# A change to a kernel

A Trainium2 kernel in raw Bass. Each change is traced through the code before it is run; then its result is given, and at the end why.

## The inputs

From the reference program:

~~~python
kernel_name = 'mk_seq_postln_d1_jaxref_r8_f2b1ae'
~~~

The reference program's inputs, by name, type and shape:

~~~text
L0_attn_hidden_states: float32 [2, 512, 512]
L0_attn_w_in: float32 [1284, 512]
L0_attn_conv_w: float32 [768, 4]
L0_attn_conv_b: float32 [768]
L0_attn_A_log: float32 [4]
L0_attn_D: float32 [4]
L0_attn_dt_bias: float32 [4]
L0_attn_w_out: float32 [512, 512]
L0_attn_ln1_w: float32 [512]
L0_attn_ln2_w: float32 [512]
L0_attn_gate_w: float32 [1792, 512]
L0_attn_up_w: float32 [1792, 512]
L0_attn_down_w: float32 [512, 1792]
L0_ffn_w_gate: float32 [1376, 512]
L0_ffn_w_up: float32 [1376, 512]
L0_ffn_w_down: float32 [512, 1376]
~~~

## The kernel

This version passes the check below. Parts that the changes do not touch are left out, as marked.

~~~python
from contextlib import ExitStack
import numpy as np
import concourse.bass as bass
from concourse import mybir
F32 = mybir.dt.float32
F32R = mybir.dt.float32r
BF16 = mybir.dt.bfloat16
ALU = mybir.AluOpType
ACT = mybir.ActivationFunctionType
P = 128
NB, L, D = 2, 512, 512
KD = D // P
NC = L // P
NT = NB * NC
H = 4
NX = 2 + H
NZ = H
TAPS = 4
FM = 1792 // P
I = 1376
FF = -(-I // P)
NIN = (NX + NZ) // 2
EPS = 1e-5
RAW = 2 * KD * P
MASKED = -3.0e38
DN_FIRST = 9
def build_schedule():
    steps, loads = [], []
    def load(kind, *which):
        loads.append((kind, *which))
        return ("load", len(loads) - 1)
    def scan_parts(b):
        parts = []
        for r in range(NC + 2):
            state = [("state", b, r - 1)] if 1 <= r <= NC else []
            enter = [("chunk", b, r)] if r < NC else []
            norm = [("norm2", b, r - 2)] if r >= 2 else []
            decay = [("decay", b, r)] if r < NC else []
            if r + 1 < NC:
                decay.append(("until", b, r + 1))
            leave = [("outproj", b, r - 1)] if 1 <= r <= NC else []
            turn = [("turn2", b, r - 2)] if r >= 2 else []
            parts += [([], state + enter, norm), (decay, turn + leave, [])]
        return parts
    steps += [("norm1", t) for t in range(NC)]
    steps += [("turn1", 0), ("turn1", 1), ("prepare",), ("turn1", 2), ("turn1", 3), load("in", 0)]
    steps += [("norm1", 4), ("norm1", 5), ("dt", 0), load("in", 1), ("norm1", 6), ("norm1", 7), ("dtturn", 0)]
    steps.append(load("in", 2))
    parts = scan_parts(0)
    for j in range(NX + NZ):
        before, after, last = parts.pop(0) if j >= NX + NZ - 2 else ([], [], [])
        steps += before + [("inproj", 0, j)]
        if j in (0, 2):
            steps.append(load("in", 3 + j // 2))
        if j == 4:
            steps.append(("until", 0, 0))
        if 3 <= j < 3 + NC:
            steps.append(("turn1", NC + j - 3))
        if j in (5, 6):
            steps.append(load("out", j - 5))
        if j == NX + NZ - 2:
            steps.append(("dt", 1))
        if j == NX + NZ - 1:
            steps.append(("dtturn", 1))
        steps += after + [("conv", 0, j)] + last
    sums = [("sumgu", f) for f in range(FF)] + [("sumdn", p) for p in range(FF // 2 + 1)]
    for j in range(NX + NZ):
        before, after, last = parts.pop(0)
        steps += before + [("inproj", 1, j)] + after + [("conv", 1, j)] + last
        if j % 2 == 1 and j < NX + NZ - 2:
            steps.append(load(*sums.pop(0)))
        if j >= NX + NZ - 2:
            steps.append(load("gu", 0, j - (NX + NZ - 2)))
        if j == NX:
            steps.append(("until", 1, 0))
    assert not parts
    parts = scan_parts(1)
    steps += sum(parts.pop(0), [])
    for f in range(FM):
        before, after, last = parts.pop(0) if parts else ([], [], [])
        steps.append(load("gu", 0, f + 2) if f + 2 < FM else load("dn", 0, f + 2 - FM))
        steps += before + [("gateup", 0, f)] + after + last
        if sums:
            steps.append(load(*sums.pop(0)))
        if f >= FM - 2:
            steps.append(("act", 0, f + 2 - FM))
    steps.append(("scales",))
    tern = [("qgu", f) for f in range(FF)] + [("qdn", p) for p in range(FF // 2 + 1)]
    for f in range(FM):
        if f % 2 == 0:
            p = f // 2 + 2
            steps.append(load("dn", 0, p) if p < FM // 2 else load("gu", 1, p - FM // 2))
        if f + 2 < FM:
            steps.append(("act", 0, f + 2))
        steps.append(("down", 0, f))
        if f % 2 == 1:
            steps.append(load(*tern.pop(0)))
    between = [("ln1", 0), ("ln1", 1), ("ln1x", 0), ("ln1", 2), ("ln1x", 1), ("ln1t", 0), ("ln1", 3), ("ln1x", 2),
               ("ln1t", 1), ("ln1x", 3), ("ln1t", 2), ("ln1t", 3)]
    for f in range(FM):
        steps.append(load("gu", 1, f + 2) if f + 2 < FM else load("dn", 1, f + 2 - FM))
        steps.append(("gateup", 1, f))
        if f == 0:
            steps += between[:4]
            between = between[4:]
        elif between:
            steps += between[:2]
            between = between[2:]
        if f >= FM - 2:
            steps.append(("act", 1, f + 2 - FM))
        if f % 2 == 1:
            steps.append(load(*tern.pop(0)))
    for f in range(FM):
        if f % 2 == 0 and f // 2 + 2 < FM // 2:
            steps.append(load("dn", 1, f // 2 + 2))
        if f + 2 < FM:
            steps.append(("act", 1, f + 2))
        steps.append(("down", 1, f))
        if f in (1, FM - 3, FM - 2):
            steps.append(load(*tern.pop(0)))
    between = [("ln1", 4), ("ln1", 5), ("ln1x", 4), ("ln1", 6), ("ln1x", 5), ("ln1t", 4), ("ln1", 7), ("ln1x", 6),
               ("ln1t", 5), ("ln1x", 7), ("ln1t", 6), ("ln1t", 7)]
    for b in range(NB):
# ... lines 124 to 138 left out
SCHEDULE, LOADS = build_schedule()
RAW_SLOTS = 3
WST_SLOTS = 3
ACT_SLOTS = 4
IN_ON_DVE = 2
INPROJ = [n for n, w in enumerate(LOADS) if w[0] == "in"]
SPLITS = [n for n, w in enumerate(LOADS) if w[0] in ("out", "gu", "dn")]
STREAMED = [n for n in SPLITS if LOADS[n][0] in ("gu", "dn")]
def psum_jobs():
    a, b = [], []
    for s in SCHEDULE:
        kind, at = s[0], s[1:]
        if kind == "dt":
            a.append(("dt", *at))
        elif kind == "inproj":
            a.append(("in", *at))
        elif kind == "gateup":
            a += [("g", *at), ("u", *at)]
        elif kind == "ffn":
            a += [("fg", *at), ("fu", *at)]
        elif kind in ("turn1", "ln1t", "scales", "dtturn"):
            b.append((kind, *at))
        elif kind == "chunk":
# ... lines 162 to 164 left out
        elif kind in ("outproj", "turn2", "ffndown"):
            b.append((kind, *at))
        elif kind == "down" and at[1] == 0:
            b += [("down", at[0], c) for c in range(NC)]
    return {j: n for n, j in enumerate(a)}, {j: n for n, j in enumerate(b)}
JOB_A, JOB_B = psum_jobs()
def layer_kernel(nc, hidden, w_in, w_dt, conv_w, conv_b, a_log, d_skip, dt_bias, w_out, ln1_w, ln2_w,
                 w_gu, w_dn, f_gu, f_dn, out):
    with ExitStack() as ctx:
        def sb(name, shape, dt=F32, scope=ctx):
            return scope.enter_context(nc.sbuf_tensor(name, shape, dt))
        def sem(name):
            return ctx.enter_context(nc.semaphore(name))
# ... lines 178 to 189 left out
        dtb_sb = sb("dtb_sb", [P, H])
        convw_sb = sb("convw_sb", [P, NX, TAPS])
        convb_sb = sb("convb_sb", [P, NX])
        minus_half = sb("minus_half", [P, 1])
        sq = sb("sq", [P, 2 * NT])
# ... lines 195 to 209 left out
        win_l = sb("win_l", [P, NIN, RAW], F32R, first)
        xbc0 = sb("xbc0", [P, NX, L], F32, first)
        sz0 = sb("sz0", [P, NZ, L], F32, first)
        first.close()
# ... lines 214 to 256 left out
        xbc, sz = (xbc0, xbc1), (sz0, sz1)
        psA = ctx.enter_context(nc.psum_tensor("psA", [P, 4, 512], F32))
        psB = ctx.enter_context(nc.psum_tensor("psB", [P, 4, 512], F32))
# ... lines 260 to 265 left out
        low_ready = sem("low_ready")
# ... lines 267 to 290 left out
        xbc_ready = sem("xbc_ready")
# ... lines 292 to 311 left out
        def bank_a(job):
            return psA[:, JOB_A[job] % 4, :]
        def bank_b(job):
            return psB[:, JOB_B[job] % 4, :]
        def freed_a(job):
            return a_free[JOB_A[job] % 4], JOB_A[job] // 4 + 1
        def freed_b(job):
            return b_free[JOB_B[job] % 4], JOB_B[job] // 4 + 1
        def heads(tile):
            return tile.rearrange("p (h q) -> p h q", h=H)
        def chunk(c):
            return slice(c * P, (c + 1) * P)
        def load_number(*load):
            return LOADS.index(load)
        def split_count(*load):
            return SPLITS.index(load_number(*load)) + 1
        def in_split(i):
            return (in_low_ready, i + 1) if i < IN_ON_DVE else (in_low_late, i + 1 - IN_ON_DVE)
        def ternary_down(f):
            return q_dn[:, f, :] if f < DN_FIRST else q_dn_end[:, f - DN_FIRST, :]
        def streamed(*load):
            return slot_parts(STREAMED.index(load_number(*load)) % WST_SLOTS)
        def slot_parts(slot):
            tile = wst[:, slot] if slot < WST_SLOTS - 1 else wst_end[:]
            return tile[:, 0, :], tile[:, 1, :]
        def raw_arrived(eng, n):
            eng.wait_ge(raw_loaded[n % RAW_SLOTS], 16 * (n // RAW_SLOTS + 1))
        def split_parts(n):
            kind, *at = LOADS[n]
            if kind == "in":
                return win_h[:, at[0], :], win_l[:, at[0], :]
            if kind == "out":
                return wout_h[:, at[0], :], wout_l[:, at[0], :]
            return slot_parts(STREAMED.index(n) % WST_SLOTS)
        def down_used(n):
            b, f = divmod(n, FM)
            if f == FM - 1:
                return b_done, JOB_B[("down", b, NC - 1)] + 1
            return act_free, (FM - 1) * b + f + 1
        def streamed_used(i):
            kind, b, f = LOADS[STREAMED[i]]
            return (a_done, JOB_A[("u", b, f)] + 1) if kind == "gu" else down_used(FM * b + 2 * f + 1)
        TERN = [n for n, w in enumerate(LOADS) if w[0] in ("qgu", "qdn")]
        SUMS = [n for n, w in enumerate(LOADS) if w[0] in ("sumgu", "sumdn")]
        TURNS = [s for s in SCHEDULE if s[0] in ("turn1", "turn2", "ln1t")]
        NORMS = [s for s in SCHEDULE if s[0] in ("norm1", "outproj", "ln1", "ln2")]
        N_CONST = 16 * 6
        def norm_number(step):
            return NORMS.index(step)
        def tile_of(step):
            return step[1] if len(step) == 2 else NC * step[1] + step[2]
        def raw_used(n):
            if n in SPLITS:
                return low_ready, SPLITS.index(n) + 1
            if n in INPROJ:
                return in_split(INPROJ.index(n))
            if n in TERN:
                return tern_ready, TERN.index(n) + 1
            return sum_ready, sum(sum_parts(m) for m in SUMS[:SUMS.index(n) + 1])
        def sum_parts(n):
            return 2 if LOADS[n][0] == "sumgu" else down_width(LOADS[n][1]) // D
        def down_width(p):
            return RAW if 2 * p + 1 < FF else D
# ... lines 375 to 377 left out
            def load_x(t):
                sp.dma_start(x[:, t, :], hidden[t]).then_inc(x_loaded[t], 16)
# ... lines 380 to 409 left out
        def _(pool):
            chain = [0]
            def link(ins):
                chain[0] += 1
                ins.then_inc(pool_chain, 1)
                pool.wait_ge(pool_chain, chain[0])
            def reciprocal_deviation(step, mean_square, factor):
                i = norm_number(step)
                link(nc.gpsimd.tensor_scalar(var[:, i:i + 1], mean_square, factor, EPS, ALU.mult, ALU.add))
                nc.gpsimd.tensor_tensor(rstd[:, i:i + 1], var[:, i:i + 1], minus_half[:], ALU.pow)\
                    .then_inc(rstd_ready, 1)
# ... lines 421 to 437 left out
            def prepare():
                pool.wait_ge(consts_loaded, N_CONST)
                pool.wait_ge(wdt_ready, 2)
                nc.gpsimd.tensor_tensor(wdt[:, :, H:2 * H], wdt_raw[:], wdt[:, :, 0:H].bitcast(F32), ALU.subtract)\
                    .then_inc(wdt_ready, 1)
                nc.gpsimd.tensor_tensor(heads(diag_d[:]), ident[:].bitcast(F32).unsqueeze(1).to_broadcast([P, H, P]),
                                        dskip_sb[:].unsqueeze(2).to_broadcast([P, H, P]), ALU.mult)\
                    .then_inc(diag_ready, 1)
            def low_part_of_input(n):
                high, low = split_parts(n)
                pool.wait_ge(in_high_ready, INPROJ.index(n) + 1)
                raw_arrived(pool, n)
                nc.gpsimd.tensor_tensor(low, raw[:, n % RAW_SLOTS, :], high.bitcast(F32), ALU.subtract)\
                    .then_inc(in_low_late, 1)
            def up_to_query(t):
                b, c = t // NC, t % NC
                pool.wait_ge(dt_ready, b + 1)
                if t >= 1:
                    last = ((t - 1) // NC, (t - 1) % NC)
                    pool.wait_ge(b_done, JOB_B[("csb" if last[1] > 0 else "seg", *last)] + 1)
                for to, part in ((until_h, adt_h), (until_l, adt_l)):
                    nc.gpsimd.tensor_tensor(
                        heads(to[:]), tri[:].unsqueeze(1).to_broadcast([P, H, P]),
                        part[:, b, H * c:H * c + H].bitcast(F32).unsqueeze(2).to_broadcast([P, H, P]),
                        ALU.mult).then_inc(until_ready, 1)
            for step in SCHEDULE:
                kind, at = step[0], step[1:]
                if kind == "load" and at[0] in SPLITS:
                    n = at[0]
                    high, low = split_parts(n)
                    pool.wait_ge(high_ready, SPLITS.index(n) + 1)
                    raw_arrived(pool, n)
                    if n in STREAMED and STREAMED.index(n) >= WST_SLOTS:
                        pool.wait_ge(*streamed_used(STREAMED.index(n) - WST_SLOTS))
                    nc.gpsimd.tensor_tensor(low, raw[:, n % RAW_SLOTS, :], high.bitcast(F32), ALU.subtract)\
                        .then_inc(low_ready, 1)
                elif kind == "norm1":
                    pool.wait_ge(sq_ready, at[0] + 1)
                    reciprocal_deviation(step, sq[:, at[0]:at[0] + 1], 1.0 / D)
                elif kind == "prepare":
                    prepare()
                elif kind == "load" and at[0] in INPROJ[IN_ON_DVE:]:
                    low_part_of_input(at[0])
                elif kind == "until":
                    up_to_query(tile_of(step))
                elif kind == "decay":
                    b, c = at
                    t = NC * b + c
                    if c < NC - 1:
# ... lines 487 to 489 left out
                        if i >= 1:
                            before = (b, c - 1) if c else (b - 1, NC - 2)
                            pool.wait_ge(b_done, JOB_B[("st", *before)] + 1)
                        nc.gpsimd.tensor_tensor(heads(xs[:]), xnbn[:, 0:P].unsqueeze(1).to_broadcast([P, H, P]),
                                                wend[:, t % 2, :].unsqueeze(2).to_broadcast([P, H, P]), ALU.mult)\
                            .then_inc(xs_ready, 1)
                    if c > 0:
                        i = (NC - 1) * b + c - 1
                        pool.wait_ge(*freed_b(("csb", b, c)))
                        pool.wait_ge(xbc_ready, NX * (b + 1))
                        nc.gpsimd.tensor_tensor(heads(ecs[:]), heads(ecs[:]), xbc[b][:, 2:NX, chunk(c)], ALU.mult)\
                            .then_inc(cs_scaled, 1)
                    pool.wait_ge(*freed_b(("cb", b, c)))
                    pool.wait_ge(diag_ready, 1)
                    nc.gpsimd.tensor_tensor(decay[:], decay[:], diag_d[:], ALU.add).then_inc(att_ready, 1)
                elif kind == "outproj":
                    t = tile_of(step)
                    i = NT + t
                    pool.wait_ge(sq_ready, i + 1)
                    reciprocal_deviation(step, sq[:, i:i + 1], 1.0 / D)
                    pool.wait_ge(*freed_b(step))
                    nc.gpsimd.tensor_tensor(x[:, t, :], x[:, t, :], nrm[:, t % 2, :], ALU.add).then_inc(u_ready, 1)
                elif kind in ("ln1", "ln2"):
                    t = tile_of(step)
                    i = t if kind == "ln1" else NT + t
                    pool.wait_ge(bn_ready, i + 1)
                    reciprocal_deviation(step, mv[:, i, 1:2], 1.0)
                elif kind == "inter":
                    b, f = at
                    n = FF * b + f
                    pool.wait_ge(inth_ready, n + 1)
                    pool.wait_ge(*freed_a(("fu", b, f)))
                    nc.gpsimd.tensor_tensor(int_l[:, f, :], prod_t[:, n % 2, :], int_h[:, f, :].bitcast(F32),
                                            ALU.subtract).then_inc(int_ready, 1)
        @block.scalar
        def _(s):
            def prepare():
                s.wait_ge(consts_loaded, N_CONST)
                s.wait_ge(wdt_ready, 1)
                nc.scalar.activation(wdt[:, :, 0:H], wdt_raw[:], ACT.Copy).then_inc(wdt_ready, 1)
                nc.scalar.activation(aneg[:], alog_sb[:], ACT.Exp).then_inc(aexp_ready, 1)
            def conv_silu(b, j):
                s.wait_ge(*freed_a(("in", b, j)))
                nc.scalar.activation(xbc[b][:, j, :], xbc[b][:, j, :], ACT.Silu).then_inc(xbc_ready, 1)
            sums = 0
            for step in SCHEDULE:
                kind, at = step[0], step[1:]
                if kind == "load" and at[0] in INPROJ + SPLITS:
                    n = at[0]
                    high, _ = split_parts(n)
                    raw_arrived(s, n)
                    if n in STREAMED and STREAMED.index(n) >= WST_SLOTS:
                        s.wait_ge(*streamed_used(STREAMED.index(n) - WST_SLOTS))
                    nc.scalar.activation(high, raw[:, n % RAW_SLOTS, :], ACT.Copy)\
                        .then_inc(in_high_ready if n in INPROJ else high_ready, 1)
                elif kind == "load" and LOADS[at[0]][0] in ("sumgu", "sumdn"):
                    n = at[0]
                    what, f = LOADS[n]
                    raw_arrived(s, n)
                    if what == "sumgu":
                        parts = [(slice(0, RAW // 2), f), (slice(RAW // 2, RAW), FF + f)]
                    else:
                        wide = down_width(f)
                        parts = [(slice(k, k + D), None) for k in range(0, wide, D)]
                    for cols, col in parts:
                        if col is None:
                            col = 2 * FF + sums
                            sums += 1
                        nc.scalar.activation(raw[:, n % RAW_SLOTS, cols], raw[:, n % RAW_SLOTS, cols], ACT.Abs,
                                             accum_out=absum[:, col:col + 1]).then_inc(sum_ready, 1)
                elif kind == "norm1":
                    t = at[0]
                    s.wait_ge(x_loaded[t], 16)
                    nc.scalar.activation(xn[:, t, :], x[:, t, :], ACT.Square, accum_out=sq[:, t:t + 1])\
                        .then_inc(sq_ready, 1)
                elif kind == "prepare":
                    prepare()
                elif kind in ("turn1", "turn2", "ln1t"):
                    t = tile_of(step)
                    s.wait_ge(b_done, JOB_B[step] + 1)
                    nc.scalar.activation(xT_h[:, :, chunk(t)], bank_b(step).rearrange("p (k q) -> p k q", k=KD),
                                         ACT.Copy).then_inc(xTh_ready, 1)
                elif kind == "dt":
                    b = at[0]
                    s.wait_ge(a_done, JOB_A[("dt", b)] + 1)
                    nc.scalar.activation(nrm[0:2 * H, b, :], bank_a(("dt", b))[0:2 * H, :], ACT.Copy)\
                        .then_inc(freed_a(("dt", b))[0], 1)
                elif kind == "dtturn":
                    b = at[0]
                    s.wait_ge(dte_in, b + 1)
                    nc.scalar.activation(dtw[:, 2, :], dtw[:, 1, :], ACT.Exp).then_inc(dte_out, 1)
                    s.wait_ge(dtl_in, b + 1)
                    nc.scalar.activation(dtw[:, 4, :], dtw[:, 3, :], ACT.Ln).then_inc(dtl_out, 1)
                elif kind == "inproj":
                    b, j = at
                    job = ("in", b, j)
                    s.wait_ge(a_done, JOB_A[job] + 1)
                    if j < NX:
                        nc.scalar.activation(xbc[b][:, j, :], bank_a(job), ACT.Identity, bias=convb_sb[:, j:j + 1],
                                             scale=convw_sb[:, j, TAPS - 1:TAPS]).then_inc(conv_begun, 1)
                    else:
                        sem_free, _ = freed_a(job)
                        nc.scalar.activation(sz[b][:, j - NX, :], bank_a(job), ACT.Silu).then_inc(sem_free, 1)
                    if 1 <= j <= NX:
                        conv_silu(b, j - 1)
                elif kind == "chunk":
                    b, c = at
                    t = NC * b + c
                    s.wait_ge(b_done, JOB_B[("xb", b, c)] + 1)
                    if t >= 1:
                        s.wait_ge(b_done, JOB_B[("y", (t - 1) // NC, (t - 1) % NC)] + 1)
                    nc.scalar.activation(xnbn[:], bank_b(("xb", b, c))[:, 0:2 * P], ACT.Copy)\
                        .then_inc(freed_b(("xb", b, c))[0], 1)
                    s.wait_ge(b_done, JOB_B[("seg", b, c)] + 1)
                    nc.scalar.activation(decay[:], bank_b(("seg", b, c)), ACT.Exp)\
                        .then_inc(freed_b(("seg", b, c))[0], 1)
                    if c > 0:
                        job = ("csb", b, c)
                        s.wait_ge(b_done, JOB_B[job] + 1)
                        nc.scalar.activation(gend[:, t % 2, :], heads(bank_b(job))[:, :, P - 1], ACT.Exp)\
                            .then_inc(gend_ready, 1)
                        s.wait_ge(gend_ready, (NC - 1) * b + c)
                        nc.scalar.activation(ecs[:], bank_b(job), ACT.Exp).then_inc(freed_b(job)[0], 1)
                elif kind == "state":
                    t = tile_of(step)
                    s.wait_ge(*freed_b(("y", *at)))
                    if t >= 1:
                        s.wait_ge(sq_ready, NT + t)
                    nc.scalar.activation(yt_h[:], yt[:], ACT.Copy).then_inc(yth_done, 1)
                elif kind == "outproj":
                    t = tile_of(step)
                    s.wait_ge(*freed_b(step))
                    nc.scalar.activation(yt_h[:], nrm[:, t % 2, :], ACT.Square,
                                         accum_out=sq[:, NT + t:NT + t + 1]).then_inc(sq_ready, 1)
                elif kind == "gateup":
                    b, f = at
                    n = FM * b + f
                    job = ("g", b, f)
                    s.wait_ge(a_done, JOB_A[job] + 1)
                    if n >= 2:
                        s.wait_ge(*freed_a(("u", (n - 2) // FM, (n - 2) % FM)))
                    nc.scalar.activation(silu_t[:, n % 2, :], bank_a(job), ACT.Silu).then_inc(freed_a(job)[0], 1)
                elif kind == "act":
                    b, f = at
                    n = FM * b + f
                    s.wait_ge(*freed_a(("u", b, f)))
                    if n >= ACT_SLOTS:
                        s.wait_ge(*down_used(n - ACT_SLOTS))
                    nc.scalar.activation(act_hl[:, n % ACT_SLOTS, 0, :], act[:, f, :], ACT.Copy).then_inc(acth_ready, 1)
                elif kind == "ffn":
# ... lines 640 to 645 left out
                    if n >= 2:
                        s.wait_ge(*freed_a(("fu", (n - 2) // FF, (n - 2) % FF)))
                    nc.scalar.activation(gate_t[:, n % 2, :], bank_a(job), ACT.Copy).then_inc(freed_a(job)[0], 1)
                elif kind == "inter":
                    b, f = at
                    n = FF * b + f
                    s.wait_ge(*freed_a(("fu", b, f)))
                    nc.scalar.activation(int_h[:, f, :], prod_t[:, n % 2, :], ACT.Copy).then_inc(inth_ready, 1)
        @block.vector
        def _(v):
            chain = [0]
            def link(ins):
                chain[0] += 1
                ins.then_inc(dve_chain, 1)
                v.wait_ge(dve_chain, chain[0])
            def turned(step):
                n = TURNS.index(step)
                t = tile_of(step)
                v.wait_ge(xTh_ready, n + 1)
                nc.vector.tensor_tensor(xT_l[:, :, chunk(t)], bank_b(step).rearrange("p (k q) -> p k q", k=KD),
                                        xT_h[:, :, chunk(t)].bitcast(F32), ALU.subtract)\
                    .then_inc(freed_b(step)[0], 1)
            def statistics(t, i):
                link(nc.vector.bn_stats(bn6[:, i % 2, :], x[:, t, :]))
                nc.vector.bn_aggr(mv[:, i, :], bn6[:, i % 2, :]).then_inc(bn_ready, 1)
            for step in SCHEDULE:
                kind, at = step[0], step[1:]
                if kind == "norm1":
                    t = at[0]
                    v.wait_ge(rstd_ready, norm_number(step) + 1)
# ... lines 676 to 678 left out
                    nc.vector.scalar_tensor_tensor(out=xn[:, t, :], in0=x[:, t, :],
                                                   scalar=rstd[:, norm_number(step):norm_number(step) + 1],
                                                   in1=ln1_sb[:], op0=ALU.mult, op1=ALU.mult).then_inc(nrm_ready, 1)
                elif kind in ("turn1", "turn2", "ln1t"):
                    turned(step)
                elif kind == "load" and at[0] in INPROJ[:IN_ON_DVE]:
                    n = at[0]
                    high, low = split_parts(n)
                    v.wait_ge(in_high_ready, INPROJ.index(n) + 1)
                    raw_arrived(v, n)
                    nc.vector.tensor_tensor(low, raw[:, n % RAW_SLOTS, :], high.bitcast(F32), ALU.subtract)\
                        .then_inc(in_low_ready, 1)
                elif kind == "dtturn":
                    b = at[0]
                    v.wait_ge(b_done, JOB_B[step] + 1)
                    v.wait_ge(aexp_ready, 1)
                    by_chunk = "p (c h) -> p c h"
                    chunks_heads = [P, NC, H]
                    parts = bank_b(step)[:, 0:2 * NC * H].rearrange("p (c a h) -> p c a h", a=2, h=H)
                    before_bias = dtw[:, 7, :].rearrange(by_chunk, h=H)
                    link(nc.vector.tensor_tensor(before_bias, parts[:, :, 0, :],
# ... lines 700 to 722 left out
                elif kind == "conv" and at[1] < NX:
# ... lines 724 to 727 left out
                    for back in range(1, TAPS):
# ... lines 729 to 732 left out
                        if back < TAPS - 1:
                            link(add)
                    add.then_inc(freed_a(job)[0], 1)
                elif kind == "decay":
                    b, c = at
# ... lines 738 to 754 left out
                elif kind == "state":
                    b, c = at
                    t = NC * b + c
                    if c < NC - 1:
# ... lines 759 to 762 left out
                        else:
                            v.wait_ge(gend_ready, (NC - 1) * b + c)
                            v.wait_ge(*freed_b(("st", b, c - 1)))
                            for h in range(H):
                                last = nc.vector.scalar_tensor_tensor(
                                    out=state[:, c % 2, chunk(h)], in0=state[:, (c - 1) % 2, chunk(h)],
                                    scalar=gend[:, t % 2, h:h + 1], in1=bank_b(job_s)[:, chunk(h)],
                                    op0=ALU.mult, op1=ALU.add)
                        last.then_inc(freed_b(job_s)[0], 1)
                    job = ("y", b, c)
                    v.wait_ge(b_done, JOB_B[job] + 1)
                    v.wait_ge(*freed_a(("in", b, NX + NZ - 1)))
                    if t >= 1:
                        v.wait_ge(yth_done, t)
# ... lines 777 to 780 left out
                elif kind == "outproj":
                    t = tile_of(step)
                    v.wait_ge(b_done, JOB_B[step] + 1)
                    before = ("dtturn", t) if t < 2 else ("turn2", (t - 2) // NC, (t - 2) % NC)
                    v.wait_ge(b_done, JOB_B[before] + 1)
                    nc.vector.tensor_tensor(nrm[:, t % 2, :], bank_b(step), x[:, t, :], ALU.add)\
                        .then_inc(freed_b(step)[0], 1)
# ... lines 788 to 796 left out
                elif kind == "gateup":
                    b, f = at
                    v.wait_ge(*freed_a(("g", b, f)))
                    job = ("u", b, f)
                    v.wait_ge(a_done, JOB_A[job] + 1)
                    nc.vector.tensor_tensor(act[:, f, :], silu_t[:, (FM * b + f) % 2, :], bank_a(job), ALU.mult)\
                        .then_inc(freed_a(job)[0], 1)
                elif kind == "act":
                    b, f = at
# ... lines 806 to 825 left out
                elif kind == "load" and LOADS[at[0]][0] in ("qgu", "qdn"):
# ... lines 827 to 831 left out
                    if what == "qdn" and 2 * f + 1 >= DN_FIRST:
                        v.wait_ge(actl_ready, NB * FM)
                    if what == "qgu":
                        parts = [(slice(0, RAW // 2), 0, q_gu[:, f, 0:RAW // 2]),
# ... lines 836 to 841 left out
                    for i, (cols, w, to) in enumerate(parts):
# ... lines 843 to 845 left out
                        if i < len(parts) - 1:
                            link(last)
                    last.then_inc(tern_ready, 1)
                elif kind == "ln1":
                    t = at[0]
                    job = ("down", t // NC, t % NC)
                    v.wait_ge(b_done, JOB_B[job] + 1)
                    v.wait_ge(u_ready, t + 1)
                    nc.vector.tensor_tensor(x[:, t, :], bank_b(job), x[:, t, :], ALU.add).then_inc(freed_b(job)[0], 1)
                    v.wait_ge(*freed_b(job))
                    statistics(t, t)
# ... lines 857 to 862 left out
                elif kind == "ffn":
                    b, f = at
                    n = FF * b + f
                    v.wait_ge(*freed_a(("fg", b, f)))
                    job = ("fu", b, f)
                    v.wait_ge(a_done, JOB_A[job] + 1)
                    if n >= 2:
                        v.wait_ge(int_ready, n - 1)
                    nc.vector.tensor_tensor(prod_t[:, n % 2, :], gate_t[:, n % 2, :], bank_a(job), ALU.mult)\
                        .then_inc(freed_a(job)[0], 1)
                elif kind == "ffndown":
                    t = tile_of(step)
# ... lines 875 to 888 left out
        def _(pe):
            def open_a(job):
                if JOB_A[job] >= 4:
                    pe.wait_ge(a_free[JOB_A[job] % 4], JOB_A[job] // 4)
                return bank_a(job)
            def open_b(job):
                if JOB_B[job] >= 4:
                    pe.wait_ge(b_free[JOB_B[job] % 4], JOB_B[job] // 4)
                return bank_b(job)
            def split_product(ps, parts, low_weights):
                for i, (sh, _, mh, ml) in enumerate(parts):
                    nc.tensor.matmul(ps, sh, mh, start=i == 0, stop=False)
                    nc.tensor.matmul(ps, sh, ml, start=False, stop=False)
                if low_weights:
                    pe.wait_ge(*low_weights)
                for i, (_, sl, mh, _) in enumerate(parts):
                    done = nc.tensor.matmul(ps, sl, mh, start=False, stop=i == len(parts) - 1)
                return done
            def turn(step, tile):
                ps = open_b(step)
                for k in range(KD):
                    done = nc.tensor.transpose(ps[:, chunk(k)], tile[:, chunk(k)], ident[:].bitcast(F32))
                done.then_inc(b_done, 1)
            def seq(tile, k, b):
                return tile[:, k, b * L:(b + 1) * L]
            pe.wait_ge(consts_ready, 1)
            for step in SCHEDULE:
                kind, at = step[0], step[1:]
                if kind == "turn1":
                    pe.wait_ge(nrm_ready, at[0] + 1)
                    turn(step, xn[:, at[0], :])
# ... lines 920 to 923 left out
                elif kind == "ln1t":
                    pe.wait_ge(ln1_ready, at[0] + 1)
                    turn(step, x[:, at[0], :])
                elif kind == "dt":
                    b = at[0]
                    for c in range(NC):
                        pe.wait_ge(*freed_b(("turn1", NC * b + c)))
                    pe.wait_ge(wdt_ready, 3)
                    ps = open_a(("dt", b))
                    for k in range(KD):
                        nc.tensor.matmul(ps, wdt[:, k, :], seq(xT_h, k, b), start=k == 0, stop=False)
                        done = nc.tensor.matmul(ps, wdt[:, k, :], seq(xT_l, k, b), start=False, stop=k == KD - 1)
                    done.then_inc(a_done, 1)
                elif kind == "dtturn":
                    b = at[0]
                    pe.wait_ge(*freed_a(("dt", b)))
                    ps = open_b(step)
                    for c in range(NC):
                        done = nc.tensor.transpose(ps[:, 2 * H * c:2 * H * (c + 1)], nrm[0:2 * H, b, chunk(c)],
                                                   ident[0:2 * H, 0:2 * H].bitcast(F32))
                    done.then_inc(b_done, 1)
                elif kind == "inproj":
                    b, j = at
                    for c in range(NC if j == 0 else 0):
                        pe.wait_ge(*freed_b(("turn1", NC * b + c)))
                    pe.wait_ge(in_high_ready, j // 2 + 1)
                    ps = open_a(("in", b, j))
                    cols = [slice(2 * P * k + P * (j % 2), 2 * P * k + P * (j % 2) + P) for k in range(KD)]
                    split_product(ps, [(win_h[:, j // 2, cols[k]], win_l[:, j // 2, cols[k]], seq(xT_h, k, b),
                                        seq(xT_l, k, b)) for k in range(KD)], in_split(j // 2)).then_inc(a_done, 1)
                elif kind == "chunk":
                    b, c = at
                    pe.wait_ge(xbc_ready, NX * (b + 1))
                    ps = open_b(("xb", b, c))
                    nc.tensor.transpose(ps[:, 0:P], xbc[b][:, 0, chunk(c)], ident[:].bitcast(F32))
                    nc.tensor.transpose(ps[:, P:2 * P], xbc[b][:, 1, chunk(c)], ident[:].bitcast(F32)).then_inc(b_done, 1)
                    ps = open_b(("cb", b, c))
                    nc.tensor.matmul(heads(ps), xbc[b][:, 1, chunk(c)], xbc[b][:, 2:NX, chunk(c)], start=True,
                                     stop=True).then_inc(b_done, 1)
                    pe.wait_ge(until_ready, 2 * (NC * b + c + 1))
                    ps = open_b(("seg", b, c))
                    nc.tensor.matmul(ps, strict[:], until_h[:], start=True, stop=False)
                    nc.tensor.matmul(ps, strict[:], until_l[:], start=False, stop=False)
                    nc.tensor.matmul(heads(ps), ident[:], maskneg[:].unsqueeze(1).to_broadcast([P, H, P]), start=False,
                                     stop=True).then_inc(b_done, 1)
                    if c > 0:
                        ps = open_b(("csb", b, c))
                        nc.tensor.matmul(ps, ones[:].to_broadcast([P, P]), until_h[:], start=True, stop=False)
                        nc.tensor.matmul(ps, ones[:].to_broadcast([P, P]), until_l[:], start=False, stop=True)\
                            .then_inc(b_done, 1)
                elif kind == "state":
# ... lines 975 to 977 left out
                    if c < NC - 1:
                        pe.wait_ge(xs_ready, (NC - 1) * b + c + 1)
                        ps = open_b(("st", b, c))
                        nc.tensor.matmul(ps, xnbn[:, P:2 * P], xs[:], start=True, stop=True).then_inc(b_done, 1)
                    ps = open_b(("y", b, c))
                    if c > 0:
                        pe.wait_ge(*freed_b(("st", b, c - 1)))
                        pe.wait_ge(cs_scaled, (NC - 1) * b + c)
                        for h in range(H):
                            nc.tensor.matmul(ps[:, chunk(h)], state[:, (c - 1) % 2, chunk(h)],
                                             ecs[:, chunk(h)], start=h == 0, stop=False)
                    pe.wait_ge(att_ready, t + 1)
                    done = nc.tensor.matmul(ps, xnbn[:, 0:P], decay[:], start=c == 0, stop=True)
                    done.then_inc(b_done, 1)
                elif kind == "outproj":
                    t = tile_of(step)
                    pe.wait_ge(y_ready, t + 1)
                    pe.wait_ge(low_ready, split_count("out", 1))
                    ps = open_b(step)
                    w = [slice(D * (h % 2), D * (h % 2) + D) for h in range(H)]
                    split_product(ps, [(yt_h[:, chunk(h)], yt_l[:, chunk(h)], wout_h[:, h // 2, w[h]],
                                        wout_l[:, h // 2, w[h]]) for h in range(H)], None).then_inc(b_done, 1)
                elif kind == "gateup":
                    b, f = at
                    pe.wait_ge(high_ready, split_count("gu", b, f))
                    for c in range(NC):
                        pe.wait_ge(*freed_b(("turn2", b, c)))
                    high, low = streamed("gu", b, f)
                    for half, job in enumerate((("g", b, f), ("u", b, f))):
                        ps = open_a(job)
                        cols = [slice((half * KD + k) * P, (half * KD + k + 1) * P) for k in range(KD)]
                        done = split_product(ps, [(high[:, cols[k]], low[:, cols[k]], seq(xT_h, k, b),
                                                   seq(xT_l, k, b)) for k in range(KD)],
                                             (low_ready, split_count("gu", b, f)) if half == 0 else None)
                        done.then_inc(a_done, 1)
                elif kind == "down":
                    b, f = at
                    n = FM * b + f
                    pe.wait_ge(high_ready, split_count("dn", b, f // 2))
                    pe.wait_ge(actl_ready, n + 1)
                    high, low = streamed("dn", b, f // 2)
                    cols = slice(D * (f % 2), D * (f % 2) + D)
                    act_high = [act_hl[:, n % ACT_SLOTS, 0, chunk(c)] for c in range(NC)]
                    act_low = [act_hl[:, n % ACT_SLOTS, 1, chunk(c)] for c in range(NC)]
                    for c in range(NC):
                        ps = open_b(("down", b, c)) if f == 0 else bank_b(("down", b, c))
                        nc.tensor.matmul(ps, act_high[c], high[:, cols], start=f == 0, stop=False)
                        nc.tensor.matmul(ps, act_low[c], high[:, cols], start=False, stop=False)
                    pe.wait_ge(low_ready, split_count("dn", b, f // 2))
                    for c in range(NC):
                        done = nc.tensor.matmul(bank_b(("down", b, c)), act_high[c], low[:, cols], start=False,
                                                stop=f == FM - 1)
                        if f == FM - 1:
                            done.then_inc(b_done, 1)
                        elif c == NC - 1:
                            done.then_inc(act_free, 1)
                elif kind == "scales":
                    pe.wait_ge(*raw_used(SUMS[-1]))
                    ps = open_b(step)
                    nc.tensor.matmul(ps[:, 0:3 * FF], ones[:].bitcast(F32).to_broadcast([P, P]), absum[:, 0:3 * FF], start=True, stop=True)\
                        .then_inc(b_done, 1)
                elif kind == "ffn":
                    b, f = at
                    pe.wait_ge(tern_ready, [LOADS[n] for n in TERN].index(("qgu", f)) + 1)
                    for c in range(NC):
                        pe.wait_ge(*freed_b(("ln1t", NC * b + c)))
                    for half, job in enumerate((("fg", b, f), ("fu", b, f))):
                        ps = open_a(job)
                        for k in range(KD):
                            w = q_gu[:, f, (half * KD + k) * P:(half * KD + k + 1) * P]
                            nc.tensor.matmul(ps, w, seq(xT_h, k, b), start=k == 0, stop=False)
                            done = nc.tensor.matmul(ps, w, seq(xT_l, k, b), start=False, stop=k == KD - 1)
                        done.then_inc(a_done, 1)
                elif kind == "ffndown":
                    b, c = at
                    ps = open_b(step)
                    pe.wait_ge(tern_ready, len(TERN))
                    for f in range(FF):
                        pe.wait_ge(int_ready, FF * b + f + 1)
                        nc.tensor.matmul(ps, int_h[:, f, chunk(c)], ternary_down(f), start=f == 0, stop=False)
                        done = nc.tensor.matmul(ps, int_l[:, f, chunk(c)], ternary_down(f), start=False,
                                                stop=f == FF - 1)
                    done.then_inc(b_done, 1)
def _columns(w, per):
    n_out, n_in = w.shape
    a = w.reshape(n_out // (per * P), per * P, n_in // P, P)
    return np.ascontiguousarray(a.transpose(0, 3, 2, 1)).reshape(n_out // (per * P), P, -1)
def _gate_up(gate, up):
    return np.ascontiguousarray(np.concatenate([_columns(gate, 1), _columns(up, 1)], axis=2))
def _down(w):
    n_out, n_in = w.shape
    a = w.T.reshape(n_in // (2 * P), 2, P, n_out)
    return np.ascontiguousarray(a.transpose(0, 2, 1, 3)).reshape(n_in // (2 * P), P, 2 * n_out)
def kernel(**inputs):
# ... lines 1072 to 1074 left out
    w_in = a["w_in"]
    order = np.concatenate([w_in[D:D + NX * P], w_in[0:D]])
    w_dt = w_in[D + NX * P:].T.reshape(KD, P, H).transpose(1, 0, 2).reshape(P, KD * H)
    def padded(w, axis, tiles):
        pad = [(0, 0), (0, 0)]
        pad[axis] = (0, tiles * P - w.shape[axis])
        return np.pad(w, pad)
    arrays = {
        "hidden": a["hidden_states"].reshape(NT, P, D),
        "w_in_t": _columns(order, 2),
        "w_dt": np.ascontiguousarray(w_dt),
        "conv_w": np.ascontiguousarray(a["conv_w"].reshape(NX, P, TAPS).transpose(1, 0, 2)),
        "conv_b": np.ascontiguousarray(a["conv_b"].reshape(NX, P).T),
        "a_log": a["A_log"].reshape(1, H),
        "d_skip": a["D"].reshape(1, H),
# ... lines 1090 to 1098 left out
    arrays = {k: np.ascontiguousarray(v) for k, v in arrays.items()}
    nc = bacc.Bacc("TRN2", target_bir_lowering=False, num_devices=1)
    args = [nc.dram_tensor(f"in_{k}", v.shape, mybir.dt.from_np(v.dtype), kind="ExternalInput").ap()
            for k, v in arrays.items()]
    out = nc.dram_tensor("out", (NT, P, D), F32, kind="ExternalOutput").ap()
# ... lines 1104 to 1107 left out
~~~

## The check

Each version is built for the chip and then run in the instruction-level simulator with its race detector on. The run must end, and the outputs must be finite and agree with the reference within bounds. A version can fail by a data race, a semaphore race, a deadlock, NaN or inf, wrong values, a read of memory that it has not written, or a refusal by the build. The simulator fills memory that was never written with NaN and refuses most reads of bytes that still belong to an earlier tile.

## Change 1, to the kernel above

~~~diff
--- before.py
+++ after.py
@@ -44,18 +44,22 @@
         return parts
     steps += [("norm1", t) for t in range(NC)]
     steps += [("turn1", 0), ("turn1", 1), ("prepare",), ("turn1", 2), ("turn1", 3), load("in", 0)]
-    steps += [("norm1", 4), ("norm1", 5), ("dt", 0), load("in", 1), ("norm1", 6), ("norm1", 7), ("dtturn", 0)]
+    steps += [("norm1", 4), ("norm1", 5), ("dt", 0), load("in", 1), ("norm1", 6), ("norm1", 7)]
     steps.append(load("in", 2))
     parts = scan_parts(0)
     for j in range(NX + NZ):
         before, after, last = parts.pop(0) if j >= NX + NZ - 2 else ([], [], [])
         steps += before + [("inproj", 0, j)]
+        if 1 <= j <= NX:
+            steps.append(("silu", 0, j - 1))
+        if j == 0:
+            steps.append(("dtturn", 0))
         if j in (0, 2):
             steps.append(load("in", 3 + j // 2))
         if j == 4:
             steps.append(("until", 0, 0))
-        if 3 <= j < 3 + NC:
-            steps.append(("turn1", NC + j - 3))
+        if 1 <= j <= NC:
+            steps.append(("turn1", NC + j - 1))
         if j in (5, 6):
             steps.append(load("out", j - 5))
         if j == NX + NZ - 2:
@@ -66,8 +70,12 @@
     sums = [("sumgu", f) for f in range(FF)] + [("sumdn", p) for p in range(FF // 2 + 1)]
     for j in range(NX + NZ):
         before, after, last = parts.pop(0)
-        steps += before + [("inproj", 1, j)] + after + [("conv", 1, j)] + last
-        if j % 2 == 1 and j < NX + NZ - 2:
+        steps += before + [("inproj", 1, j)] + after + last
+        if j % 2 == 1:
+            steps += [("conv", 1, j - 1), ("conv", 1, j)]
+        elif 2 <= j <= NX:
+            steps += [("silu", 1, j - 2), ("silu", 1, j - 1)]
+        if j % 2 == 1 and j < NX + NZ - 2 or j == 0:
             steps.append(load(*sums.pop(0)))
         if j >= NX + NZ - 2:
             steps.append(load("gu", 0, j - (NX + NZ - 2)))
@@ -78,13 +86,14 @@
     steps += sum(parts.pop(0), [])
     for f in range(FM):
         before, after, last = parts.pop(0) if parts else ([], [], [])
+        if f == FM - 1:
+            steps.append(("scales",))
         steps.append(load("gu", 0, f + 2) if f + 2 < FM else load("dn", 0, f + 2 - FM))
         steps += before + [("gateup", 0, f)] + after + last
         if sums:
             steps.append(load(*sums.pop(0)))
         if f >= FM - 2:
             steps.append(("act", 0, f + 2 - FM))
-    steps.append(("scales",))
     tern = [("qgu", f) for f in range(FF)] + [("qdn", p) for p in range(FF // 2 + 1)]
     for f in range(FM):
         if f % 2 == 0:
@@ -528,9 +537,6 @@
                 s.wait_ge(wdt_ready, 1)
                 nc.scalar.activation(wdt[:, :, 0:H], wdt_raw[:], ACT.Copy).then_inc(wdt_ready, 1)
                 nc.scalar.activation(aneg[:], alog_sb[:], ACT.Exp).then_inc(aexp_ready, 1)
-            def conv_silu(b, j):
-                s.wait_ge(*freed_a(("in", b, j)))
-                nc.scalar.activation(xbc[b][:, j, :], xbc[b][:, j, :], ACT.Silu).then_inc(xbc_ready, 1)
             sums = 0
             for step in SCHEDULE:
                 kind, at = step[0], step[1:]
@@ -590,8 +596,10 @@
                     else:
                         sem_free, _ = freed_a(job)
                         nc.scalar.activation(sz[b][:, j - NX, :], bank_a(job), ACT.Silu).then_inc(sem_free, 1)
-                    if 1 <= j <= NX:
-                        conv_silu(b, j - 1)
+                elif kind == "silu":
+                    b, j = at
+                    s.wait_ge(*freed_a(("in", b, j)))
+                    nc.scalar.activation(xbc[b][:, j, :], xbc[b][:, j, :], ACT.Silu).then_inc(xbc_ready, 1)
                 elif kind == "chunk":
                     b, c = at
                     t = NC * b + c
@@ -1022,11 +1030,10 @@
                     for c in range(NC):
                         ps = open_b(("down", b, c)) if f == 0 else bank_b(("down", b, c))
                         nc.tensor.matmul(ps, act_high[c], high[:, cols], start=f == 0, stop=False)
-                        nc.tensor.matmul(ps, act_low[c], high[:, cols], start=False, stop=False)
-                    pe.wait_ge(low_ready, split_count("dn", b, f // 2))
-                    for c in range(NC):
-                        done = nc.tensor.matmul(bank_b(("down", b, c)), act_high[c], low[:, cols], start=False,
-                                                stop=f == FM - 1)
+                        if c == 0:
+                            pe.wait_ge(low_ready, split_count("dn", b, f // 2))
+                        nc.tensor.matmul(ps, act_high[c], low[:, cols], start=False, stop=False)
+                        done = nc.tensor.matmul(ps, act_low[c], high[:, cols], start=False, stop=f == FM - 1)
                         if f == FM - 1:
                             done.then_inc(b_done, 1)
                         elif c == NC - 1:
~~~

### Trace

1. Hunks in the diff's order.
- `("dtturn", 0)` moves from before `load("in", 2)` to just after `("inproj", 0, 0)`. It touches `nrm`, `dtw`, a psB bank and `dte_in`/`dte_out`.
- For b=0, `("silu", 0, j-1)` steps appear at j=1..6, and `("turn1", 4..7)` moves from j=3..6 to j=1..4 (`xT_h`, `xT_l`, psB).
- For b=1, conv steps are paired at odd j and silu steps at j=2,4,6. One more sum load sits at j=0 (`raw`, `absum`, `LOADS`).
- `("scales",)` moves ahead of gateup(0,13).
- In the scalar engine, `conv_silu` becomes the `silu` branch (`xbc`, `xbc_ready`).
- In PE `down`, the low pass merges into the single loop over c (psB, `b_done`, `act_free`).

2. Does the later dtturn(0) renumber psB? Old order: turn1 0..3 = jobs 0..3, dtturn(0) = 4, turn1 4..7 = 5..8. New order: dtturn at j=0 and turn1(4) at j=1, so the numbers are the same. turn1(7) is job 8, bank 0, and `open_b` waits `b_free[0] >= 2`, which needs the DVE's dtturn(0) release. On DVE that step stands at j=0, ahead of turn1(7) at j=4.

3. Can dtturn(0) block after inproj(0,0)? On PE, inproj(0,0) waits `in_high_ready >= 1` and `in_low_ready >= 1`. Both come from `load("in", 0)`, which ACT and DVE reach before dtturn. Then PE waits `freed_a(("dt", 0))` = `a_free[0] >= 1`, incremented by ACT in the dt step. ACT meets inproj(0,0) before dtturn's `s.wait_ge(dte_in, 1)`, and that inproj wait needs only PE's `a_done`. The next increment of `a_free[0]` belongs to job 4 = in(0,3), which PE opens later, so no other increment meets the wait. The Pool's `dt_ready >= 1` is first needed by `until(0,0)` at j=4, after DVE's step.

4. Are the bytes in `nrm[0:8, 0, :]` intact until the later transpose? The printed next writer is DVE outproj(0,0), with `before = ("dtturn", t)` and a wait on its `b_done`. It runs in b=1, j=1. That wait covers the move.

5. Do earlier turn1 steps hit `xT` in use? turn1(4..7) writes columns 512..1023. inproj(0,j) reads `seq(xT_h, k, 0)`, columns 0..511, so the ranges are disjoint. Their `xn` inputs are guarded by `pe.wait_ge(nrm_ready, at[0] + 1)`, and norm1 4..7 all precede. `TURNS` keeps its order, so `xTh_ready` `n + 1` still names the same turn.

6. silu for b=0. At j=1 the sequence is inproj(0,1), silu(0,0), then conv(0,1); conv(0,0) was scheduled at j=0. ACT order of conv_begun and Silu matches the old call inside inproj. The last is j=6, silu(0,5). Count: 6 increments, so `xbc_ready >= 6` at chunk(0,0) (j=8) is met.

7. psA numbering for b=1: dt0=0, in(0,0..8)=1..9, dt1=10, in(0,9)=11, in(1,j)=12+j. Does pairing the convs starve PE?
- in(1,3)=15 needs in(0,9), freed by ACT.
- in(1,4)=16 needs job 12, conv(1,0), now scheduled at j=1.
- in(1,5) needs conv(1,1), also j=1. in(1,6) and in(1,7) need conv(1,2) and conv(1,3) at j=3. in(1,8) and in(1,9) need conv(1,4) and conv(1,5) at j=5.

Every wait points to an earlier schedule step. What stands before conv(1,0) on DVE now is state(0,0), decay(0,1) and outproj(0,0). The printed waits of state and outproj need `freed_a(("in", 0, 9))`, y and outproj `b_done`, none of which needs conv(1,·). The body of decay on DVE is left out, but its schedule inputs are chunk(0,1) products.

8. silu for b=1: j=2 gives 0,1; j=4 gives 2,3; j=6 gives 4,5. At j=2, ACT waits `freed_a(("in",1,0))` = `a_free[0] >= 4` and `freed_a(("in",1,1))` = `a_free[1] >= 4`. These are DVE conv(1,0) and conv(1,1) releases, which need `conv_begun` from inproj(1,0) and (1,1), earlier on ACT. The in-place Silu on `xbc[1]` therefore starts after DVE's last add completes. Total `xbc_ready` is 12 before chunk(1,0), which comes after j=9. Could early b=1 silus satisfy the `>= 6` wait wrongly? ACT issues them after all six of b=0, and its queue is strict FIFO, so the first six are b=0's.

9. Conv order on DVE stays 0..5 per b, so a `conv_begun` count per j still matches; the wait itself is among the left-out lines 724 to 727. Steps ("conv", 1, 6..9) match no branch because of `at[1] < NX`.

10. Loads. There are 11 + 6 = 17 sums. In b=1 they go at j=0,1,3,5,7, that is 5. The 12 others go at f=0..11. `scales` sits at the head of f=13, so all 17 precede it. Its wait is `raw_used(SUMS[-1])`: sums of 2 per sumgu = 22, plus 2·5+1 = 11 for sumdn, total 33 increments and 33 = 3·FF columns of `absum`. All are written before the matmul. ACT produces the last at f=11, before anything depending on PE's scales step.

11. Is the raw ring still sound under the new `LOADS` order? sumgu(0) is load 7, slot 1, after in(4) = load 4. `raw_arrived`, `raw_used` and `load_number` are computed from `LOADS`, so each count follows. In place Abs on `raw` is followed by `sum_ready`, the count that `raw_used` returns. SP's own wait is left out. `STREAMED` contains only gu and dn in unchanged order, so weight slots do not shift. Would `absum` at j=0 meet an aliased buffer? The allocation is left out; win and xbc0 stay in use past j=1 as well, where the first write used to be.

12. scales' psB number: scan_parts(1) has 12 parts, one popped ahead and 11 at f=0..10, so the last turn2 is at f=10. gateup and act take no psB bank. scales keeps its number, just ahead of down(0,0..3). PE waits there for ACT sums and a bank freed by DVE's earlier turn; gateup(0,13) follows. DVE's scales body is left out; its result is wanted by qgu loads later.

13. `down`. Per c the order is high·high with `start=f == 0`, low weights, then act_low·high with `stop=f == FM - 1`. Is low read before ready? At c=0 the `low_ready` wait precedes the first low matmul, and it covers c=1..3 on PE's in-order matmuls. Four groups lie in four separate banks (consecutive JOB_B numbers), so each start flag clears only its own. The Trainium skill's PSUM page gives the zero region as the written bank and quadrants, so interleaving is harmless here.

14. Completion in `down`: at f=13, c=0 increments `b_done` before c=1's matmuls. ln1(0) then reads bank of c=0 only, while PE writes other banks. `act_free` rides the last matmul of c=3, after every read of `act_hl` and of the streamed slot; TensorE matmuls complete in program order. For f=0 of b=1, `open_b` for c=1..3 now falls after the low wait. Pool's dn(1,0) low step depends on streamed slot i−3, an earlier user, so no cycle arises. Operands are unchanged views; only fp32 summation order shifts.

15. Weighing. No cycle, lost wait or changed bank number shows up. The riskiest new access is the grouped Silu on `xbc[1]` after a delayed conv, closed by `s.wait_ge(*freed_a(("in", b, j)))`; next is the merged low matmul, closed by the `low_ready` wait at c=0. Residual risk lies in the unseen DVE bodies for decay and scales and in aliased allocations. The forecast is that the version passes.

Verdict before the run: it passes the check (chance of passing: 90 in 100).

### Result

The version passed the check.

## Why change 1 passed

A near version deadlocked:

~~~text
DeadlockException: Deadlock detected!
simulate(): machine quiescent with 27 timeline(s) still parked — deadlock:
  core 0 I-1671: parked on SemWait { wait: SyncWait { sync_type: semaphore, id: 137, ant_name: Some("xTh_ready"), wait_mode: sem_ge_imm, wait_value: Some(9), wait_reg: None }, receive_overhead_ns: 7 }
  core 0 I-2813: parked on SemWait { wait: SyncWait { sync_type: semaphore, id: 132, ant_name: Some("b_free2"), wait_mode: sem_ge_imm, wait_value: Some(7), wait_reg: None }, receive_overhead_ns: 29 }
[cut]
~~~

From that version to this one:

~~~diff
--- before.py
+++ after.py
@@ -51,4 +51,6 @@
         before, after, last = parts.pop(0) if j >= NX + NZ - 2 else ([], [], [])
         steps += before + [("inproj", 0, j)]
+        if 1 <= j <= NX:
+            steps.append(("silu", 0, j - 1))
         if j == 0:
             steps.append(("dtturn", 0))
@@ -72,4 +74,6 @@
         if j % 2 == 1:
             steps += [("conv", 1, j - 1), ("conv", 1, j)]
+        elif 2 <= j <= NX:
+            steps += [("silu", 1, j - 2), ("silu", 1, j - 1)]
         if j % 2 == 1 and j < NX + NZ - 2 or j == 0:
             steps.append(load(*sums.pop(0)))
@@ -534,7 +538,4 @@
                 nc.scalar.activation(wdt[:, :, 0:H], wdt_raw[:], ACT.Copy).then_inc(wdt_ready, 1)
                 nc.scalar.activation(aneg[:], alog_sb[:], ACT.Exp).then_inc(aexp_ready, 1)
-            def conv_silu(b, j):
-                s.wait_ge(*freed_a(("in", b, j)))
-                nc.scalar.activation(xbc[b][:, j, :], xbc[b][:, j, :], ACT.Silu).then_inc(xbc_ready, 1)
             sums = 0
             for step in SCHEDULE:
@@ -596,6 +597,8 @@
                         sem_free, _ = freed_a(job)
                         nc.scalar.activation(sz[b][:, j - NX, :], bank_a(job), ACT.Silu).then_inc(sem_free, 1)
-                    if 1 <= j <= NX:
-                        conv_silu(b, j - 1)
+                elif kind == "silu":
+                    b, j = at
+                    s.wait_ge(*freed_a(("in", b, j)))
+                    nc.scalar.activation(xbc[b][:, j, :], xbc[b][:, j, :], ACT.Silu).then_inc(xbc_ready, 1)
                 elif kind == "chunk":
                     b, c = at
~~~

The easiest place to break is batch 1, j=3. There DVE meets turn2(0,0) before conv(1,2). `TURNS` puts turn2(0,0) ninth, so DVE's `v.wait_ge(xTh_ready, n + 1)` is a wait for 9, and only ACT's own turn2 step supplies the ninth increment.

In the near version, ACT's inproj(1,3) ran `conv_silu(b, j - 1)`, which waits for in(1,2) to be freed by conv(1,2). ACT stood before turn2 while DVE stood in turn2 before the conv, which is a cycle. The first printed wait, `xTh_ready` at 9, fits DVE there. The second, `b_free2` at 7, is likely PE opening xb(0,3), job 30, whose bank turn2(0,0), job 26, must free. ACT's own wait would be `a_free[2] >= 4`; it is not among the printed lines.

This version places `steps += [("silu", 1, j - 2), ("silu", 1, j - 1)]` at even j. Silu(1,2) and silu(1,3) come at j=4, after ACT's turn2(0,0) and after DVE's convs at j=3. The rule comes from the code: an engine runs its steps in order, so a wait must be fed by a step that the other engine can reach without this engine's later steps. The message confirms it for the simulator.

On a chip. No chip run of this version is shown, and a pass in the simulator leaves that open.

The trace in hindsight. The forecast was right. Steps 7 and 8 decided it, but incompletely: step 7 listed what precedes conv(1,0) on DVE and stopped before j=3, and step 8 never set turn2's `xTh_ready` wait against the silu wait. Step 12 is false in "a bank freed by DVE's earlier turn": the jobs just before scales are y(1,3), turn2(1,2), outproj(1,3), turn2(1,3), so the job four back is y(1,3). The result settles for the simulator the doubts on DVE's decay and scales bodies and on the `absum` allocation. Steps 7, 9, 11 and 12 touched left-out lines.

To carry over. When producer steps are moved later or paired in a shared schedule, check each consumer wait on another in-order engine against everything the producer's engine must now pass first, including waits back on the consumer's later steps.
